# A change to a kernel

A Trainium2 kernel in Tile. Each change is traced through the code before it is run; then its result is given, and at the end why.

## The inputs

From the reference program:

~~~python
kernel_name = 'mk_prb_d2_jaxref_r4_18b752'
~~~

The reference program's inputs, by name, type and shape:

~~~text
L0_attn_x: float32 [8, 512, 256]
L0_attn_W_DKV: float32 [256, 64]
L0_attn_W_UK: float32 [64, 256]
L0_attn_W_UV: float32 [64, 256]
L0_attn_W_UQ: float32 [256, 256]
L0_attn_W_O: float32 [256, 256]
L0_ffn_w1_w: float32 [1024, 256]
L0_ffn_w1_s: float32 [1024]
L0_ffn_w2_w: float32 [1024, 256]
L0_ffn_w2_s: float32 [1024]
L0_ffn_h1_w: float32 [1024, 1024]
L0_ffn_h1_s: float32 [1024]
L0_ffn_h2_w: float32 [1024, 1024]
L0_ffn_h2_s: float32 [1024]
L0_ffn_w3_w: float32 [256, 1024]
L0_ffn_w3_s: float32 [256]
L1_attn_Wqkv: float32 [768, 256]
L1_attn_Wout: float32 [256, 256]
L1_attn_Wpos: float32 [16, 4]
L1_attn_coeffs: float32 [4, 101]
L1_ffn_controller: float32 [256, 16, 4]
L1_ffn_f1: float32 [256, 16, 4, 64]
L1_ffn_f2: float32 [16, 4, 64, 256]
L1_ffn_bias: float32 [16, 4, 64]
~~~

## The kernel

This version passes the check below. Parts that the changes do not touch are left out, as marked.

~~~python
from collections import deque
from contextlib import ExitStack
import numpy as np
import concourse.bass as bass
import concourse.tile as tile
from concourse import mybir
from concourse._compat import with_exitstack
from concourse.masks import make_identity
F32 = mybir.dt.float32
F32R = mybir.dt.float32r
I32 = mybir.dt.int32
BF16 = mybir.dt.bfloat16
# ... lines 13 to 15 left out
PSUM = bass.MemoryType.PSUM
DRAM = bass.MemoryType.DRAM
P = 128
B, S, D = 8, 512, 256
NT = B * S // P
TPB = S // P
H, HD = 16, 16
LAT = 64
HID = 1024
NO = HID // P
NTAP, NFILT, RES = 101, 4, 128
ES, ESZ, NE = 64, 64, 16
SKEW = 896
BIG = 1e30
# ... lines 30 to 44 stand in the diff
    idx = np.clip(np.round(dist * np.float32(RES - 1)).astype(np.int32), 0, RES - 1)
    at = idx[None, :] - np.arange(NTAP)[:, None]
    ramp = np.zeros((NTAP, 2 * S), np.float32)
    ramp[:, : 2 * S - 1] = np.where(at >= 0, proto[np.maximum(at, 0)], 0.0)
    return c, ramp
@with_exitstack
def block_kernel(ctx: ExitStack, tc: tile.TileContext, a: dict, out: bass.AP):
    nc = tc.nc
    cpool = ctx.enter_context(tc.tile_pool(name="const", bufs=1))
    dram = ctx.enter_context(tc.tile_pool(name="dram", bufs=1, space=DRAM))
    turn = [0]
    def evacuate(dst, src):
        turn[0] ^= 1
        if turn[0]:
            nc.vector.tensor_copy(dst, src)
# ... lines 60 to 68 stand in the diff
    x2d = dram.tile([B * S, D], F32, name="x2d")
    xnd = dram.tile([B * P, 2 * S], F32, name="xnd")
    cst = cpool.tile([P, C_ALL], F32, name="cst")
    nc.scalar.dma_start(cst, a["cst"])
    ident = cpool.tile([P, P], F32, name="ident")
    make_identity(nc, ident)
    def load_k(pool, name, width, eng, k=D):
        t = pool.tile([P, k // P, width], F32, name=name)
        eng.dma_start(t, a[name].rearrange("(k p) n -> p k n", p=P))
# ... lines 78 to 83 stand in the diff
    def norm_steps(layer, b, pool):
        for t in range(TPB):
# ... lines 86 to 108 stand in the diff
            pass
    def transpose_steps(srcs, dst, psum, tag, evacuate):
        for i in range(0, len(srcs), 2):
            ps = psum.tile([P, 2, 2, P], F32, tag=tag, name="xT_ps")
            for j in range(2):
                for d in range(2):
                    nc.tensor.transpose(ps[:, d, j, :], srcs[i + j][:, d * P : (d + 1) * P], ident)
            yield
            evacuate(
                dst[:, :, i * P : (i + 2) * P],
                ps.rearrange("p d j q -> p d (j q)"),
            )
# ... lines 121 to 133 stand in the diff
        mybir.EngineType.Activation,
# ... lines 135 to 148 stand in the diff
            self.work = pool("aw", 2)
            self.pts = pool("pts", 3)
            self.prp = pool("prep", 2)
            self.cnp = pool("cn", cn_bufs)
            self.stacks = []
            for i in range(stacks):
                qs = self.fixed.tile([P, 4, S], F32R, name=f"qs{i}")
                ks = self.fixed.tile([P, 4, S], F32R, name=f"ks{i}")
                self.stacks.append((qs, ks))
            self.vst = []
            for i in range(2 if causal else 1):
                self.vst.append(self.fixed.tile([P, 4, TPB, 4, 2 * HD], F32, name=f"vst{i}"))
            self.qd = {b: dram.tile([2 * D, S], F32, name=f"qd{int(causal)}{b}") for b in range(B)}
            self.kd = {b: dram.tile([2 * D, S], F32, name=f"kd{int(causal)}{b}") for b in range(B)}
            self.vd = {b: dram.tile([P, 4 * S], F32, name=f"vd{int(causal)}{b}") for b in range(B)}
# ... lines 164 to 169 stand in the diff
            nc.gpsimd.memset(ks[64:, :, :].bitcast(F32), 0.0)
# ... lines 171 to 178 stand in the diff
        def leave_v(self, b):
            nc.sync.dma_start(self.vd[b], self.vst[b % len(self.vst)].rearrange("p g j r e -> p (g j r e)"))
        def load(self, t):
            if t >= len(self.order):
                return
            b, g = self.order[t]
            if 0 < t < len(self.stacks):
                self.clear(t)
            qs, ks = self.stacks[t % len(self.stacks)]
            rows = slice(g * 8 * HD, (g + 1) * 8 * HD)
            q = self.qd[b][rows, :].rearrange("(r p) t -> p r t", p=2 * HD)
            k = self.kd[b][rows, :].rearrange("(r p) t -> p r t", p=2 * HD)
            for i in range(2):
                nc.sync.dma_start(qs[32 * i : 32 * i + 32].bitcast(F32), q)
            nc.sync.dma_start(ks[0:32].bitcast(F32), k)
            nc.sync.dma_start(ks[32:48].bitcast(F32), k[16:32])
            nc.sync.dma_start(ks[48:64].bitcast(F32), k[0:16])
            v = self.work.tile([P, TPB, 4, 2 * HD], F32, tag="v", name="v", bufs=len(self.stacks) + 1)
            nc.sync.dma_start(v.rearrange("p j r e -> p (j r e)"), self.vd[b][:, g * S : (g + 1) * S])
            least = self.work.tile([P, TPB, 4], F32, tag="least", name="least", bufs=3)
            self.jobs[t] = {"qs": qs, "ks": ks, "v": v, "least": least, "p": {}}
        def first(self, s, r):
            t, c = divmod(s, 4)
# ... lines 202 to 213 stand in the diff
                rhs=job["ks"][:ROW_M, r, :n],
                start=True,
                stop=True,
            )
            if self.causal:
                add = cst[:, C_CAUSAL + 384 - c * P : C_CAUSAL + S]
            else:
                add = self.bias_of(self.order[t][1], r, c)
            junk = self.work.tile([P, S], F32, tag="junk", name="junk")
            nc.vector.tensor_tensor_reduce(
                junk[:, :width], ps[:, :width], add, 1.0, 3e38, ALU.add, ALU.min, job["least"][:, c, r : r + 1]
            )
        def maxima(self, t):
            job = self.jobs[t]
            parts = self.work.tile([P, TPB, 2, 4], F32R, tag="parts", name="parts")
# ... lines 229 to 234 stand in the diff
                    ps[:, c * P : (c + 1) * P], parts[:, c].rearrange("p l r -> p (l r)").bitcast(F32), ident
                )
            yield True
            rows = self.work.tile([8, S], F32R, tag="rows", name="rows")
            nc.scalar.copy(rows, ps)
            for part in range(2):
                nc.sync.dma_start(
                    job["qs"][ROW_M + part : ROW_M + part + 1].bitcast(F32), rows[4 * part : 4 * part + 4, :].bitcast(F32)
                )
            yield
        def second(self, n, r):
            t, j = divmod(n, 4)
            job = self.jobs[t]
            lo = j * P if self.causal else 0
            base = min(lo, 256)
            if r == 0:
                job["p"][j] = self.pts.tile([P, 4, S], F32, tag="pt", name="pt")
            pt = job["p"][j]
            pair = base == 256
            if not pair or r % 2 == 0:
                job["t"] = self.ps_t.tile([P, S], F32, tag="t", name="t_ps")
            ps = job["t"]
            at = 256 * (1 - r % 2) if pair else 0
            nc.tensor.matmul(
                ps[:, base - at : S - at],
                lhsT=job["ks"][:, r, j * P : (j + 1) * P],
                rhs=job["qs"][:, r, base:],
# ... lines 262 to 264 left out
            if not self.causal:
                nc.vector.tensor_tensor(pt[:, r, :], ps, self.bias_of(self.order[t][1], r, j), ALU.add)
                nc.scalar.activation(pt[:, r, :], pt[:, r, :], AF.Exp, scale=-1.0)
            elif not pair:
                nc.scalar.activation(pt[:, r, lo:], ps[:, lo:], AF.Exp, scale=-1.0)
            elif r % 2:
                nc.scalar.activation(
                    pt[:, r - 1 : r + 1, lo:],
                    ps.rearrange("p (r q) -> p r q", r=2)[:, :, lo - 256 :],
# ... lines 274 to 276 left out
            if self.causal and r == 3:
                nc.gpsimd.affine_select(
                    out=pt[:, :, lo : lo + P],
                    in_=pt[:, :, lo : lo + P],
# ... lines 281 to 286 left out
        def weigh(self, n):
            t, j = divmod(n, 4)
            job = self.jobs[t]
            lo = j * P if self.causal else 0
            if j == 0:
                job["ctx"] = self.ps_c.tile([P, S], F32, tag="c", name="ctx_ps")
            for r in range(4):
                nc.tensor.matmul(
                    job["ctx"][32 * r : 32 * r + 32, lo:],
                    lhsT=job["v"][:, j, r, :],
                    rhs=job["p"][j][:, r, lo:],
                    start=(j == 0),
                    stop=(j == 3),
                )
        def finish(self, t):
            b, g = self.order[t]
            if g == 3 and self.fetch is not None:
                self.fetch(b)
            cx = self.work.tile([P, S], F32, tag="cx", name="cx")
# ... lines 306 to 311 stand in the diff
            yield True
            by_head = tp.rearrange("p c (r e) -> p c r e", e=2 * HD)
            inv = self.work.tile([P, TPB, 4], F32, tag="inv", name="inv")
            nc.vector.reciprocal(inv, by_head[:, :, :, HD])
            if b not in self.cn:
                self.cn[b] = self.cnp.tile([P, TPB, D], F32, tag="cn", name="cn")
            nc.vector.tensor_tensor(
                self.cn[b][:, :, g * 4 * HD : (g + 1) * 4 * HD].rearrange("p c (r e) -> p c r e", e=HD),
                by_head[:, :, :, :HD],
                inv.unsqueeze(3).to_broadcast([P, TPB, 4, HD]),
                ALU.mult,
            )
# ... lines 324 to 329 stand in the diff
                ps = self.ps_m.tile([P, S], F32, tag="m", name="ct_ps")
                for c in range(TPB):
                    nc.tensor.transpose(ps[:, c * P : (c + 1) * P], cn[:, c, d * P : (d + 1) * P], ident)
# ... lines 333 to 338 stand in the diff
                    for d in range(2):
                        nc.tensor.matmul(
                            ps[:, i, :],
                            lhsT=cnT[:, d, (c + i) * P : (c + i + 1) * P],
                            rhs=self.w_out[:, d, :],
                            start=(d == 0),
                            stop=(d == 1),
                        )
                yield True
                nc.vector.tensor_add(x[b][:, c : c + 2, :], x[b][:, c : c + 2, :], ps)
                yield
            self.done(b)
        def run(self, extra):
            jobs = len(self.order)
            behind, urgent, held = deque(), deque(), [None]
            def advance(queue, n=1):
                for _ in range(n):
                    while queue:
                        try:
                            next(queue[0])
                            break
                        except StopIteration:
                            queue.popleft()
            def close():
                while held[0] or urgent or behind:
                    queue = held[0] or urgent or behind
                    try:
                        held[0] = queue if next(queue[0]) else None
                        return
                    except StopIteration:
# ... lines 369 to 385 stand in the diff
                        self.first(s, r)
                    if 0 <= n < 4 * jobs:
                        self.second(n, r)
                    if r == self.late and 0 <= n - 1 < 4 * jobs:
                        self.weigh(n - 1)
# ... lines 391 to 409 stand in the diff
        scales = {}
        for name in ("s1", "s2", "sh1", "sh2"):
            scales[name] = wpool.tile([P, NO], F32, name=name)
            nc.gpsimd.dma_start(scales[name], a[name])
        s3 = wpool.tile([P, D], F32, name="s3")
        nc.gpsimd.dma_start(s3, a["s3"].partition_broadcast(P))
        ffw = (("w1T", D, HID), ("w2T", D, HID), ("h1T", HID, HID), ("h2T", HID, HID), ("w3T", HID, D))
        copied = {n: dram.tile([k, w], F32, name=f"{n}_c") for n, k, w in ffw}
        somed = dram.tile([P, 1], I32, name="somed")
        flag = wpool.tile([1, 1], I32, name="flag")
        def look_at_weights(pool):
            bits = pool.tile([P, HID], I32, name="bits")
# ... lines 422 to 434 stand in the diff
            some = pool.tile([P, 1], I32, name="some")
            nc.vector.tensor_single_scalar(bits, bits, 4095, ALU.bitwise_and)
            nc.vector.tensor_reduce(some, bits, AX.X, ALU.max)
            nc.sync.dma_start(somed, some)
            row = pool.tile([1, P], I32, name="row")
            nc.sync.dma_start(row, somed.rearrange("p o -> o p"))
            yield
            nc.vector.tensor_reduce(flag, row, AX.X, ALU.max)
            yield
        with ExitStack() as st:
            qkvw = st.enter_context(tc.tile_pool(name="qkvw", bufs=1))
            wdkv = load_k(qkvw, "wdkv", LAT, nc.scalar)
            wuq = load_k(qkvw, "wuq", D, nc.scalar)
            wuk = qkvw.tile([LAT, D], F32, name="wuk")
            nc.scalar.dma_start(wuk, a["wuk"])
# ... lines 450 to 456 stand in the diff
            nc.gpsimd.dma_start(coef, a["coeffs"])
            wpos = sp.tile([NFILT, H], F32, name="wpos")
            nc.gpsimd.dma_start(wpos, a["wposT"])
            def bias_by_distance():
                t_ps = att.ps_m.tile([NTAP, H], F32, tag="m", name="t_ps")
                nc.tensor.matmul(t_ps, lhsT=coef, rhs=wpos, start=True, stop=True)
                yield
                taps = sp.tile([NTAP, H], F32, name="taps")
                nc.vector.tensor_scalar_mul(taps, t_ps, -1.0)
                yield
                for i in range(2):
                    half = slice(i * S, (i + 1) * S)
                    ramp = sp.tile([NTAP, S], F32, tag="ramp", name="ramp")
                    nc.gpsimd.dma_start(ramp, a["ramp"][:, half])
                    vb_ps = att.ps_m.tile([H, S], F32, tag="m", name="vb_ps")
                    nc.tensor.matmul(vb_ps, lhsT=taps, rhs=ramp, start=True, stop=True)
                    yield
                    vb = sp.tile([H, S], F32, tag="vb", name="vb")
                    evacuate(vb, vb_ps)
                    nc.gpsimd.dma_start(vbias[:, half], vb)
# ... lines 477 to 494 stand in the diff
                ckv = pool.tile([LAT, S], F32, tag="ckv", name="ckv")
                yield
                evacuate(ckv, c_ps)
                yield
                yield from project(
                    pool, psum, "m", lambda k, m: wuq[:, k, m * P : (m + 1) * P], lambda k: xnT[:, k, :], 2, 2,
                    lambda m, ps: split(pool, ps, -(HD**-0.5), att.qd[b][2 * m * P : 2 * (m + 1) * P, :]),
                )
                yield from project(
                    pool, psum, "m", lambda k, m: wuk[:, m * P : (m + 1) * P], lambda k: ckv, 1, 2,
                    lambda m, ps: split(pool, ps, 1.0, att.kd[b][2 * m * P : 2 * (m + 1) * P, :]),
                )
                for t in range(0, TPB, 2):
                    v_ps = psum.tile([P, 2, D], F32, tag="m", name="v_ps")
                    for j in range(2):
                        nc.tensor.matmul(
                            v_ps[:, j, :], lhsT=ckv[:, (t + j) * P : (t + j + 1) * P], rhs=wuv, start=True, stop=True
                        )
                    yield
                    att.keep_v(b, t, v_ps)
                    yield
# ... lines 516 to 537 stand in the diff
                wp = st.enter_context(tc.tile_pool(name="ffm", bufs=1))
                xin = st.enter_context(tc.tile_pool(name="ffx", bufs=2))
                hid = st.enter_context(tc.tile_pool(name="hid", bufs=2))
                tmp = st.enter_context(tc.tile_pool(name="fft", bufs=2))
                ps_f = st.enter_context(tc.tile_pool(name="ps_f", bufs=6, space=PSUM))
                ps_o = st.enter_context(tc.tile_pool(name="ps_o", bufs=2, space=PSUM))
                xT = {}
                def fetch(b):
                    xT[b] = xin.tile([P, 2, S], F32, tag="xT", name="xT")
                    nc.sync.dma_start(xT[b].rearrange("p k n -> p (k n)"), xnd[b * P : (b + 1) * P, :])
                    fetch_x(xin, b, x1d)
                fetch(0)
                ws = {}
                for n, k, w in ffw:
                    ws[n] = wp.tile([P, k // P, w], WT, name=f"{n}_m")
                    src = (copied[n] if fast else a[n]).rearrange("(k p) n -> p k n", p=P)
                    dst = ws[n].bitcast(F32) if fast else ws[n]
                    for q in range(0, k // P, 2):
                        nc.sync.dma_start(dst[:, q : q + 2, :], src[:, q : q + 2, :])
                def parts(t, k, value):
# ... lines 558 to 560 left out
                    nc.vector.tensor_tensor(t[1][:, k, :], value, t[0][:, k, :].bitcast(F32), ALU.subtract)
# ... lines 562 to 565 left out
                def product(ps, pairs):
                    for i, (l, r) in enumerate(pairs):
                        nc.tensor.matmul(ps, lhsT=l, rhs=r, start=(i == 0), stop=(i == len(pairs) - 1))
                for b in range(B):
# ... lines 570 to 575 left out
                    if b + 1 < B:
# ... lines 577 to 580 left out
                    for o in range(NO):
                        cols = slice(o * P, (o + 1) * P)
                        gate = ps_f.tile([P, S], F32, tag="f", name="gate")
                        product(gate, [(ws["w1T"][:, k, cols], p[:, k, :]) for k in range(2) for p in xs])
                        val = ps_f.tile([P, S], F32, tag="f", name="val")
                        product(val, [(ws["w2T"][:, k, cols], p[:, k, :]) for k in range(2) for p in xs])
# ... lines 587 to 589 left out
                        nc.vector.scalar_tensor_tensor(hf, val, scales["s2"][:, o : o + 1], sg, ALU.mult, ALU.mult)
                        parts(ha, o, hf)
                    for w, sc in (("h1T", "sh1"), ("h2T", "sh2")):
                        hb = hidden(NO)
                        for o in range(NO):
                            cols = slice(o * P, (o + 1) * P)
                            ps = ps_f.tile([P, S], F32, tag="f", name="hid_ps")
                            product(ps, [(ws[w][:, k, cols], p[:, k, :]) for k in range(NO) for p in ha])
# ... lines 598 to 601 left out
                    for t in range(TPB):
                        rows = slice(t * P, (t + 1) * P)
                        ps = ps_o.tile([P, D], F32, tag="o", name="ffo")
                        product(ps, [(p[:, k, rows], ws["w3T"][:, k, :]) for k in range(NO) for p in ha])
                        y = tmp.tile([P, D], F32, tag="y", name="y")
                        nc.vector.tensor_mul(y, s3, ps)
                        nc.vector.tensor_add(x[b][:, t, :], x[b][:, t, :], y)
                    norm_stats(1, b, tmp)
                    leave_x(b, x2d)
        differ = nc.values_load(flag[0:1, 0:1], min_val=0, max_val=4095)
        with tc.If(differ == 0) as arm:
            feed_forward(True)
        with arm.Else():
            feed_forward(False)
    x3d = dram.tile([B * S, D], F32, name="x3d")
# ... lines 617 to 661 stand in the diff
                    psum,
                    "m",
                    lambda k, m: wqkv[:, k, kind * D + m * P : kind * D + (m + 1) * P],
                    lambda k: xt[:, k, :],
                    2,
                    2,
                    lambda m, ps: split(pool, ps, scale, dst[b][2 * m * P : 2 * (m + 1) * P, :]),
                )
            for t in range(0, TPB, 2):
                v_ps = psum.tile([P, 2, D], F32, tag="m", name="v_ps")
                for j in range(2):
                    for k in range(2):
                        nc.tensor.matmul(
                            v_ps[:, j, :],
                            lhsT=xt[:, k, (t + j) * P : (t + j + 1) * P],
                            rhs=wqkv[:, k, 2 * D : 3 * D],
                            start=(k == 0),
# ... lines 679 to 707 stand in the diff
    NG = 64
    TT = 8
    NQ = 4
    QS = ES // NQ
    with ExitStack() as st:
        fpool = st.enter_context(tc.tile_pool(name="experts", bufs=1))
        xpool = st.enter_context(tc.tile_pool(name="x", bufs=B))
        work = st.enter_context(tc.tile_pool(name="mw", bufs=2))
        one = st.enter_context(tc.tile_pool(name="mw1", bufs=1))
        ps_a = st.enter_context(tc.tile_pool(name="ps_a", bufs=2, space=PSUM))
        ps_b = st.enter_context(tc.tile_pool(name="ps_b", bufs=6, space=PSUM))
# ... lines 719 to 722 left out
        for qd in range(NQ):
# ... lines 724 to 727 left out
            f1.append(t1)
            t2 = fpool.tile([P, QS // 2, D], F32, tag=f"f2_{qd}", name=f"f2_{qd}")
# ... lines 730 to 732 left out
            f2.append(t2)
        def tok(ch, tt):
            return ch * 2 + tt // TPB, tt % TPB
        def route(ch):
            perm_ps = ps_a.tile([P, TT, ES], F32, tag="a", name="perm_ps")
            for i in range(2):
                xt = one.tile([P, 2, S], F32, tag="xt", name="xt")
                transpose_tiles([xn1[2 * ch + i][:, t, :] for t in range(TPB)], xt, ps_a, "a")
# ... lines 741 to 745 left out
                lg = work.tile([ES, S // NE, NE], F32, tag="lg", name="lg")
                nc.vector.tensor_tensor(
                    lg,
                    l_ps.rearrange("p (g t) -> p g t", t=NE),
                    cst[:ES, C_TIE : C_TIE + NE].unsqueeze(1).to_broadcast([ES, S // NE, NE]),
                    ALU.add,
                )
                top = work.tile([ES, S // NE], F32, tag="top", name="top")
                nc.vector.tensor_reduce(top, lg, AX.X, ALU.max)
                won = work.tile([ES, S // NE, NE], F32, tag="won", name="won")
# ... lines 756 to 759 left out
                for t in range(TPB):
                    nc.tensor.transpose(
                        perm_ps[:, i * TPB + t, :], wf[:, t * P : (t + 1) * P], ident[:ES, :ES]
                    )
            perm = work.tile([P, TT, ES], F32, tag="perm", name="perm")
            evacuate(perm, perm_ps)
            return perm
        def gather(ch, qd, perm):
            sel = work.tile([P, 2, QS, NG], F32, tag="sel", name="sel")
            permT = work.tile([P, TT, P], F32, tag="permT", name="permT")
            for t0 in range(0, TT, 4):
                pt_ps = ps_a.tile([P, 4, P], F32, tag="a", name="pmT_ps")
                for t1 in range(t0, t0 + 4, 2):
                    g_ps = ps_b.tile([P, 2, 2, P], F32, tag="b", name="g_ps")
                    for j in range(2):
                        tt = t1 + j
                        b, t = tok(ch, tt)
                        bd = work.tile([P, 8, QS], F32, tag="bd", name="bd", bufs=4)
                        nc.gpsimd.tensor_tensor(
                            bd,
                            perm[:, tt, qd * QS : (qd + 1) * QS].unsqueeze(1).to_broadcast([P, 8, QS]),
                            cst[:, C_GM : C_GM + 8].unsqueeze(2).to_broadcast([P, 8, QS]),
                            ALU.mult,
# ... lines 783 to 799 left out
        def up(qd, sel):
# ... lines 801 to 811 left out
            inner = work.tile([P, QS // 2, NG], F32, tag="inner", name="inner")
            for r in range(QS // 2):
                nc.scalar.activation(
# ... lines 815 to 817 left out
                    bias=fbias[:, qd * (QS // 2) + r : qd * (QS // 2) + r + 1],
                )
            return inner
        def combine(ch, qd, inner, permT):
            down = work.tile([P, 2, NG, QS], F32, tag="down", name="down")
            for d in range(2):
                d_ps = [ps_b.tile([P, QS // 2, NG], F32, tag="b", name="d_ps") for _ in range(2)]
# ... lines 825 to 838 left out
            for t1 in range(0, TT, 2):
                i_ps = ps_b.tile([P, 2, D], F32, tag="b", name="i_ps")
# ... lines 841 to 847 left out
                rows = work.tile([P, 2, D], F32, tag="rows", name="rows")
                evacuate(rows, i_ps)
                y_ps = ps_b.tile([P, 2, D], F32, tag="b", name="y_ps")
                for j in range(2):
                    nc.tensor.matmul(y_ps[:, j, :], lhsT=permT[:, t1 + j, :], rhs=rows[:, j, :], start=True, stop=True)
# ... lines 853 to 861 left out
        for b in range(B):
            xn1[b] = fpool.tile([P, TPB, D], F32, tag=f"xn{b}", name=f"xn1_{b}")
            nc.sync.dma_start(xn1[b], xn1d[b * S : (b + 1) * S, :].rearrange("(t p) d -> p t d", p=P))
            fetch_x(xpool, b, x3d)
        perms = {0: route(0)}
        sel, permT = gather(0, 0, perms[0])
        for i, (ch, qd) in enumerate(units):
# ... lines 869 to 876 left out
def kernel(**inputs):
    import concourse.bacc as _bacc
    from concourse.bass_utils import run_bass_kernel_spmd as _run
    i = {k: np.asarray(v) for k, v in inputs.items()}
    def columns(v):
        return v.reshape(-1, P).T
    cst, ramp = shape_constants()
    laid = {
        "x": i["L0_attn_x"].reshape(B * S, D),
# ... lines 886 to 889 left out
        "wo": i["L0_attn_W_O"],
# ... lines 891 to 904 left out
        "ctrl": i["L1_ffn_controller"].reshape(D, ES),
        "f1": i["L1_ffn_f1"].reshape(D, ES * ESZ),
        "f2": i["L1_ffn_f2"].reshape(ES * ESZ, D),
        "fbias": columns(i["L1_ffn_bias"].reshape(-1)),
        "cst": cst,
# ... lines 910 to 913 left out
    for name, v in laid.items():
        v = np.ascontiguousarray(v)
        arrays[f"in_{name}"] = v
        args[name] = nc.dram_tensor(f"in_{name}", v.shape, mybir.dt.from_np(v.dtype), kind="ExternalInput").ap()
    out = nc.dram_tensor("out_0", (B * S, D), F32, kind="ExternalOutput").ap()
# ... lines 919 to 921 left out
    return r.results[0]["out_0"].reshape(B, S, D)
~~~

## The check

Each version is built for the chip and then run in the instruction-level simulator with its race detector on. The run must end, and the outputs must be finite and agree with the reference within bounds. A version can fail by a data race, a semaphore race, a deadlock, NaN or inf, wrong values, a read of memory that it has not written, or a refusal by the build. The simulator fills memory that was never written with NaN and refuses most reads of bytes that still belong to an earlier tile. Tile gives a tile its slot at its first write; tiles of one tag take their slots in the order in which the code first writes them, while other ready work may be reordered; a deadlock over slots is found when the kernel is built.

## Change 1, to the kernel above

~~~diff
--- before.py
+++ after.py
@@ -30,15 +30,13 @@
 EPS = 1e-5
 C_GM = 0
 C_TIE = 8
-C_REV = 24
-C_CAUSAL = 152
-C_ALL = 664
+C_CAUSAL = 24
+C_ALL = 536
 def shape_constants():
     p = np.arange(P)
     c = np.zeros((P, C_ALL), np.float32)
     c[:, C_GM : C_GM + 8] = (p // NE)[:, None] == np.arange(8)[None, :]
     c[:, C_TIE : C_TIE + NE] = np.float32(1e-6) * (np.arange(NE, dtype=np.float32) * np.float32(1.0 / (NE - 1)))
-    c[:, C_REV : C_REV + P] = np.eye(P)[::-1]
     c[:, C_CAUSAL : C_CAUSAL + S] = np.where(np.arange(S)[None, :] - 384 > p[:, None], BIG, 0.0)
     proto = np.arange(RES, dtype=np.float32) * np.float32(1.0 / (RES - 1))
     dist = np.abs(np.arange(2 * S - 1) - (S - 1)).astype(np.float32) / np.float32(S - 1)
@@ -60,9 +58,9 @@
         else:
             nc.scalar.copy(dst, src)
     x = {}
-    def fetch_x(pool, b, src):
-        x[b] = pool.tile([P, TPB, D], F32, tag="x", name="x")
-        nc.sync.dma_start(x[b], src[b * S : (b + 1) * S, :].rearrange("(t p) d -> p t d", p=P))
+    def fetch_x(pool, b, src, tag="x", to=x):
+        to[b] = pool.tile([P, TPB, D], F32, tag=tag, name="x")
+        nc.sync.dma_start(to[b], src[b * S : (b + 1) * S, :].rearrange("(t p) d -> p t d", p=P))
     def leave_x(b, dst):
         nc.sync.dma_start(dst[b * S : (b + 1) * S, :].rearrange("(t p) d -> p t d", p=P), x[b])
     x1d = dram.tile([B * S, D], F32, name="x1d")
@@ -78,6 +76,8 @@
         return t
     mv = cpool.tile([P, 2, NT, 2], F32, name="mv")
     rstd = cpool.tile([P, 2, NT], F32, name="rstd")
+    power = cpool.tile([P, TPB], F32, name="power")
+    nc.gpsimd.memset(power, -0.5)
     def norm_stats(layer, b, pool):
         for _ in norm_steps(layer, b, pool):
             pass
@@ -86,23 +86,23 @@
             st = pool.tile([P, 6], F32, tag="bn", name="bn")
             nc.vector.bn_stats(st, x[b][:, t, :])
             nc.vector.bn_aggr(mv[:, layer, b * TPB + t, :], st)
+            if t % 2:
+                yield
         ve = pool.tile([P, TPB], F32, tag="ve", name="ve")
         nc.vector.tensor_scalar_add(ve, mv[:, layer, b * TPB : (b + 1) * TPB, 1], EPS)
-        sd = pool.tile([P, TPB], F32, tag="sd", name="sd")
-        yield
-        nc.scalar.activation(sd, ve, AF.Sqrt)
         yield
         r0 = pool.tile([P, TPB], F32, tag="r0", name="r0")
-        nc.vector.reciprocal(r0, sd)
+        nc.gpsimd.tensor_tensor(r0, ve, power, ALU.pow)
+        yield
         r2 = pool.tile([P, TPB], F32, tag="r2", name="r2")
         nc.vector.tensor_mul(r2, r0, r0)
         nc.vector.tensor_mul(r2, r2, ve)
         nc.vector.tensor_scalar(r2, r2, -0.5, 1.5, ALU.mult, ALU.add)
         nc.vector.tensor_mul(rstd[:, layer, b * TPB : (b + 1) * TPB], r0, r2)
-    def normalise(layer, b, t, dst):
+    def normalise(layer, b, t, dst, src=None):
         i = b * TPB + t
         nc.vector.tensor_scalar(
-            dst, x[b][:, t, :], mv[:, layer, i, 0:1], rstd[:, layer, i : i + 1], ALU.subtract, ALU.mult
+            dst, (x[b] if src is None else src)[:, t, :], mv[:, layer, i, 0:1], rstd[:, layer, i : i + 1], ALU.subtract, ALU.mult
         )
     def transpose_tiles(srcs, dst, psum, tag):
         for _ in transpose_steps(srcs, dst, psum, tag, evacuate):
@@ -121,13 +121,14 @@
             yield
     ROW_M = 96
     def split(pool, ps, scale, dst):
+        rows = dst.rearrange("(h l i) t -> l h i t", l=2, i=HD)
         hi = pool.tile([P, S], F32R, tag="hi", name="hi")
         nc.scalar.activation(hi, ps, AF.Copy, scale=scale)
+        nc.sync.dma_start(rows[0], hi.bitcast(F32))
+        yield
         lo = pool.tile([P, S], F32R, tag="lo", name="lo")
         nc.vector.scalar_tensor_tensor(lo, ps, scale, hi.bitcast(F32), ALU.mult, ALU.subtract)
-        rows = dst.rearrange("(h l i) t -> l h i t", l=2, i=HD)
-        for part, t in enumerate((hi, lo)):
-            nc.sync.dma_start(rows[part], t.bitcast(F32))
+        nc.sync.dma_start(rows[1], lo.bitcast(F32))
     ORDERED = {
         mybir.EngineType.PE,
         mybir.EngineType.DVE,
@@ -135,14 +136,17 @@
         mybir.EngineType.Pool,
         mybir.EngineType.SP,
     }
+    def pause():
+        for _ in range(2):
+            yield
     class Attention:
         def __init__(self, st, causal, order, lag, stacks, bias_of, w_out, fetch, done, cn_bufs):
             self.late = 3 if causal else 1
             self.causal, self.order, self.lag, self.bias_of = causal, order, lag, bias_of
             self.w_out, self.fetch, self.done = w_out, fetch, done
             pool = lambda name, bufs, **k: st.enter_context(tc.tile_pool(name=name, bufs=bufs, **k))
-            self.ps_s = pool("ps_s", 2, space=PSUM)
-            self.ps_t = pool("ps_t", 3, space=PSUM)
+            self.ps_s = pool("ps_s", 3 if causal else 2, space=PSUM)
+            self.ps_t = pool("ps_t", 2 if causal else 3, space=PSUM)
             self.ps_c = pool("ps_c", 1, space=PSUM)
             self.ps_m = pool("ps_m", 2, space=PSUM)
             self.fixed = pool("stacks", 1)
@@ -164,6 +168,7 @@
             self.jobs = {}
             self.cn = {}
             self.tasks = deque()
+            self.spare = deque()
         def clear(self, i):
             qs, ks = self.stacks[i]
             nc.gpsimd.memset(qs[64:, :, :].bitcast(F32), 0.0)
@@ -171,8 +176,8 @@
             nc.gpsimd.memset(ks[ROW_M : ROW_M + 2, :, :].bitcast(F32), -1.0)
             if i < len(self.vst):
                 nc.gpsimd.memset(self.vst[i], 1.0)
-        def keep_v(self, b, t, v_ps):
-            nc.vector.tensor_copy(
+        def keep_v(self, b, t, v_ps, copy=nc.vector.tensor_copy):
+            copy(
                 self.vst[b % len(self.vst)][:, :, t : t + 2, :, :HD].rearrange("p g j r e -> p j g r e"),
                 v_ps.rearrange("p j (g r e) -> p j g r e", g=4, e=HD),
             )
@@ -202,12 +207,7 @@
             job = self.jobs[t]
             width = (c + 1) * P if self.causal else S
             n = max(width, 256)
-            if n == 256:
-                if r % 2 == 0:
-                    job["s"] = self.ps_s.tile([P, S], F32, tag="s", name="s_ps")
-                ps = job["s"][:, r % 2 * n : r % 2 * n + n]
-            else:
-                ps = self.ps_s.tile([P, S], F32, tag="s", name="s_ps")
+            ps = self.ps_s.tile([P, S], F32, tag="s", name="s_ps")
             nc.tensor.matmul(
                 ps[:, :n],
                 lhsT=job["qs"][:ROW_M, r, c * P : (c + 1) * P],
@@ -229,6 +229,7 @@
             nc.vector.tensor_copy(parts[:, :, 0, :], job["least"])
             nc.vector.tensor_tensor(parts[:, :, 1, :], job["least"], parts[:, :, 0, :].bitcast(F32), ALU.subtract)
             yield
+            yield from pause()
             ps = self.ps_m.tile([8, S], F32, tag="m", name="m_ps")
             for c in range(TPB):
                 nc.tensor.transpose(
@@ -306,6 +307,7 @@
             nc.scalar.copy(cx, self.jobs[t]["ctx"])
             del self.jobs[t]
             yield
+            yield from pause()
             tp = self.ps_m.tile([P, TPB, P], F32, tag="m", name="tp_ps")
             for c in range(TPB):
                 nc.tensor.transpose(tp[:, c, :], cx[:, c * P : (c + 1) * P], ident)
@@ -324,6 +326,7 @@
             yield
             if g < 3:
                 return
+            yield from pause()
             cn = self.cn.pop(b)
             cnT = self.work.tile([P, 2, S], F32, tag="cnT", name="cnT", bufs=1)
             for d in range(2):
@@ -333,6 +336,7 @@
                 yield True
                 nc.scalar.copy(cnT[:, d, :], ps)
                 yield
+            yield from pause()
             for c in range(0, TPB, 2):
                 ps = self.ps_m.tile([P, 2, D], F32, tag="m", name="o_ps")
                 for i in range(2):
@@ -369,17 +373,18 @@
                         queue.popleft()
                         held[0] = None
             self.clear(0)
-            for task in extra(-1):
-                for _ in task:
-                    pass
+            extra(-1)
+            while self.tasks:
+                advance(self.tasks)
             self.load(0)
             for n in range(-self.lag, 4 * jobs + 1):
                 s = n + self.lag
                 if s < 4 * jobs and s % 4 == 0:
-                    while self.tasks:
-                        advance(self.tasks)
-                    self.tasks.extend(extra(s // 4))
-                if s < 4 * jobs and s % 4 == 2:
+                    extra(s // 4)
+                if s < 4 * jobs and s % 4 == (0 if self.causal else 2):
+                    if s // 4 % 4 == 3:
+                        while self.tasks:
+                            advance(self.tasks)
                     self.load(s // 4 + 1)
                 for r in range(4):
                     if s < 4 * jobs:
@@ -391,19 +396,21 @@
                         if n % 4 == 0:
                             behind.append(self.finish(n // 4 - 1))
                     close()
-                    advance(self.tasks)
+                    advance(self.tasks or self.spare)
                 if s < 4 * jobs and s % 4 == 3:
                     urgent.append(self.maxima(s // 4))
             while behind or urgent:
                 close()
+            while self.spare:
+                advance(self.spare)
     def project(pool, psum, tag, lhs_of, rhs_of, nk, n_chunks, keep):
         for m in range(n_chunks):
             ps = psum.tile([P, S], F32, tag=tag, name="proj_ps")
             for k in range(nk):
                 nc.tensor.matmul(ps, lhsT=lhs_of(k, m), rhs=rhs_of(k), start=(k == 0), stop=(k == nk - 1))
-            yield None
-            keep(m, ps)
-            yield None
+            yield
+            yield from keep(m, ps)
+            yield
     vbias = dram.tile([H, 2 * S], F32, name="vbias")
     with ExitStack() as layer0:
         wpool = layer0.enter_context(tc.tile_pool(name="ffw", bufs=1))
@@ -422,13 +429,14 @@
             nc.vector.memset(bits, 0)
             behind = None
             for n, k, w in ffw:
-                nc.sync.dma_start(copied[n], a[n])
                 rows = HID // w
                 for r in range(0, k // P, rows):
                     st = pool.tile([P, rows, w], F32, tag="st", name="st", bufs=2)
-                    nc.sync.dma_start(st, a[n][r * P : (r + rows) * P, :].rearrange("(k p) n -> p k n", p=P))
+                    at = slice(r * P, (r + rows) * P)
                     if behind is not None:
                         nc.vector.tensor_tensor(bits, bits, behind, ALU.bitwise_or)
+                    nc.sync.dma_start(st, a[n][at, :].rearrange("(k p) n -> p k n", p=P))
+                    nc.sync.dma_start(copied[n][at, :], a[n][at, :])
                     behind = st.rearrange("p k n -> p (k n)").bitcast(I32)
                     yield
             nc.vector.tensor_tensor(bits, bits, behind, ALU.bitwise_or)
@@ -450,7 +458,7 @@
             wuv = qkvw.tile([LAT, D], F32, name="wuv")
             nc.scalar.dma_start(wuv, a["wuv"])
             wo = load_k(qkvw, "wo", D, nc.scalar)
-            xpool = st.enter_context(tc.tile_pool(name="x0", bufs=3))
+            xpool = st.enter_context(tc.tile_pool(name="x0", bufs=4))
             sp = st.enter_context(tc.tile_pool(name="setup", bufs=1))
             looks = look_at_weights(sp)
             coef = sp.tile([NFILT, NTAP], F32, name="coef")
@@ -477,18 +485,18 @@
                     yield
             def prep0(b):
                 pool, psum = att.prp, att.ps_m
-                fetch_x(xpool, b, a["x"])
-                yield
                 yield from norm_steps(0, b, pool)
                 xn = [pool.tile([P, D], F32, tag="xn", name="xn", bufs=4) for _ in range(TPB)]
                 for t in range(TPB):
                     normalise(0, b, t, xn[t])
                     if t % 2:
                         yield
+                yield from pause()
                 xnT = pool.tile([P, 2, S], F32, tag="xnT", name="xnT")
                 for i in range(0, TPB, 2):
                     yield from transpose_steps(xn[i : i + 2], xnT[:, :, i * P : (i + 2) * P], psum, "m", evacuate)
                 nc.sync.dma_start(xnd[b * P : (b + 1) * P, :], xnT.rearrange("p k n -> p (k n)"))
+                yield from pause()
                 c_ps = psum.tile([LAT, S], F32, tag="m", name="c_ps")
                 for k in range(2):
                     nc.tensor.matmul(c_ps, lhsT=wdkv[:, k, :], rhs=xnT[:, k, :], start=(k == 0), stop=(k == 1))
@@ -516,22 +524,24 @@
                 att.leave_v(b)
             def extra0(t):
                 if t < 0:
-                    return [prep0(0)]
-                more = []
+                    fetch_x(xpool, 0, a["x"])
+                    fetch_x(xpool, 1, a["x"])
+                    att.tasks.append(prep0(0))
+                    return
                 if t % 4 == 0 and t // 4 + 1 < B:
-                    more.append(prep0(t // 4 + 1))
-                if t == 2:
-                    more.append(bias_by_distance())
+                    att.tasks.append(prep0(t // 4 + 1))
+                if t % 4 == 3 and t // 4 + 2 < B:
+                    fetch_x(xpool, t // 4 + 2, a["x"])
+                if t == 3:
+                    att.spare.append(bias_by_distance())
                 if t % 4:
-                    more.append(next(looks, None) for _ in range(1 + (t > 16)))
-                return more
+                    next(looks, None)
             att = Attention(
-                st, True, [(b, g) for b in range(B) for g in range(4)], 8, 4, None, wo, None, lambda b: leave_x(b, x1d), 2
+                st, True, [(b, g) for b in range(B) for g in range(4)], 7, 4, None, wo, None, lambda b: leave_x(b, x1d), 2
             )
             with tc.manual_schedule(engines=ORDERED):
                 att.run(extra0)
-                for _ in looks:
-                    raise RuntimeError("weights left unseen")
+                assert next(looks, None) is None
         def feed_forward(fast):
             WT = F32R if fast else F32
             with ExitStack() as st:
@@ -617,45 +627,32 @@
     xn1d = dram.tile([B * S, D], F32, name="xn1d")
     with ExitStack() as st:
         lpool = st.enter_context(tc.tile_pool(name="l1", bufs=1))
-        xpool = st.enter_context(tc.tile_pool(name="x1", bufs=2))
-        bpool = st.enter_context(tc.tile_pool(name="bias", bufs=2))
-        skp = st.enter_context(tc.tile_pool(name="skew", bufs=1))
+        xpool = st.enter_context(tc.tile_pool(name="x1", bufs=1))
+        bpool = st.enter_context(tc.tile_pool(name="bias", bufs=1))
         wqkv = load_k(lpool, "wqkvT", 3 * D, nc.scalar)
         wout = load_k(lpool, "woutT", D, nc.scalar)
         bias = {}
-        def build_bias(g):
-            bias[g] = []
-            for r in range(4):
-                h = 4 * g + r
-                sk = skp.tile([P, SKEW], F32, tag="sk", name="sk")
-                row = vbias[h : h + 1, 0:1]
-                nc.sync.dma_start(sk, bass.AP(row.tensor, row.offset, [[1, P], [1, SKEW]]))
-                t = bpool.tile([P, SKEW], F32, tag=f"bias{r}", name=f"bias{r}")
-                bias[g].append(t)
-                for i in range(2):
-                    cols = slice(i * (SKEW // 2), (i + 1) * (SKEW // 2))
-                    ps = att1.ps_m.tile([P, SKEW // 2], F32, tag="m", name="b_ps")
-                    nc.tensor.matmul(ps, lhsT=cst[:, C_REV : C_REV + P], rhs=sk[:, cols], start=True, stop=True)
-                    yield
-                    nc.scalar.copy(t[:, cols], ps)
-                    yield
+        def fetch_bias(g):
+            for h in range(4 * g, 4 * g + 4):
+                bias[h] = bpool.tile([P, SKEW], F32, name=f"bias{h}")
+                row = vbias[h : h + 1, P - 1 : P]
+                nc.sync.dma_start(bias[h], bass.AP(row.tensor, row.offset, [[-1, P], [1, SKEW]]))
         def prep1(b):
             pool, psum = att1.prp, att1.ps_m
-            fetch_x(xpool, b, x2d)
-            yield
-            yield
             xn = pool.tile([P, TPB, D], F32, tag="xn", name="xn", bufs=1)
             for t in range(TPB):
-                normalise(1, b, t, xn[:, t, :])
+                normalise(1, b, t, xn[:, t, :], x_in.pop(b) if t == TPB - 1 else x_in[b])
                 if t % 2:
                     yield
             nc.sync.dma_start(xn1d[b * S : (b + 1) * S, :].rearrange("(t p) d -> p t d", p=P), xn)
             yield
+            yield from pause()
             xt = pool.tile([P, 2, S], F32, tag="xt", name="xt", bufs=1)
             for i in range(0, TPB, 2):
                 yield from transpose_steps(
                     [xn[:, i + j, :] for j in range(2)], xt[:, :, i * P : (i + 2) * P], psum, "m", nc.scalar.copy
                 )
+            yield from pause()
             for kind, dst, scale in ((0, att1.qd, -(HD**-0.5)), (1, att1.kd, 1.0)):
                 yield from project(
                     pool,
@@ -679,29 +676,35 @@
                             stop=(k == 1),
                         )
                 yield
-                att1.keep_v(b, t, v_ps)
+                att1.keep_v(b, t, v_ps, nc.scalar.copy)
                 yield
             att1.leave_v(b)
+        x_in = {}
         def extra1(t):
             if t < 0:
-                return [prep1(0), build_bias(0), prep1(1)]
-            more = []
-            if t + 2 < B:
-                more.append(prep1(t + 2))
-            if t % B == 2 and t // B < 3:
-                more.append(build_bias(t // B + 1))
-            return more
+                fetch_x(xpool, 0, x2d, "in", x_in)
+                fetch_bias(0)
+                att1.tasks.append(prep1(0))
+                return
+            if t == 0:
+                fetch_x(xpool, 1, x2d, "in", x_in)
+            if t < 3:
+                fetch_bias(t + 1)
+            if t % 4 == 0 and t // 4 + 1 < B:
+                att1.tasks.append(prep1(t // 4 + 1))
+            if t % 4 == 3 and t // 4 + 2 < B:
+                fetch_x(xpool, t // 4 + 2, x2d, "in", x_in)
         att1 = Attention(
             st,
             False,
-            [(b, g) for g in range(4) for b in range(B)],
+            [(b, g) for b in range(B) for g in range(4)],
             6,
             3,
-            lambda g, r, c: bias[g][r][:, (TPB - 1 - c) * P : (TPB - 1 - c) * P + S],
+            lambda g, r, c: bias[4 * g + r][:, (TPB - 1 - c) * P : (TPB - 1 - c) * P + S],
             wout,
             lambda b: fetch_x(xpool, b, x2d),
             lambda b: leave_x(b, x3d),
-            B,
+            2,
         )
         with tc.manual_schedule(engines=ORDERED):
             att1.run(extra1)
~~~

### Trace

1. Hunks in order.
 - Constants: `C_REV` goes, `C_CAUSAL = 24`, `C_ALL = 536`.
 - `fetch_x` gains `tag` and `to`.
 - A `power` tile is memset to -0.5. `norm_steps` loses `sd` and uses a GpSimd `ALU.pow`. `normalise` gains `src`.
 - `split` becomes a generator with one yield.
 - `pause()` yields twice.
 - PSUM: causal `ps_s` 3 and `ps_t` 2. `self.spare` is new and `keep_v` takes a copy function.
 - `first` always takes a whole "s" tile.
 - `maxima` gains one pause and `finish` gains three.
 - `run`: `extra` now appends tasks itself, and causal `load` moves to `s % 4 == 0`.
 - `project` uses `yield from keep`.
 - `look_at_weights` copies per slice. `x0` gets 4 bufs. `extra0` is rewritten and lag goes 8 to 7.
 - Layer 1: 16 bias tiles are fetched by a step of -1, jobs run batch-major, and cn bufs go 8 to 2.

2. Constants. Columns 24..535 hold the causal mask, and 24+512=536. The only reader of `C_REV` printed was `build_bias`, which is removed. The slice `C_CAUSAL + 384 - c*P : C_CAUSAL + S` keeps width (c+1)*128. This is consistent.

3. Norm. `power` is written once before any `norm_steps`. Both `tensor_tensor` inputs are SBUF [128,4] fp32, so GpSimd touches no PSUM. r0 = ve^-0.5, and the Newton step 1.5 - 0.5*r0²*ve matches. `st` is rewritten per t under tag "bn", which is ordinary rotation.

4. PSUM banks. Causal 3+2+1+2=8, non-causal 2+3+1+2=8. "s" tiles are [128,512] fp32, one bank each, and `ps[:, :n]` has n from 256 to 512. Nothing is exceeded.

5. SBUF in layer 0, bytes per partition:
 - const: 2144+512+512+256+32=3456
 - ffw: 128+1024+32=1184
 - qkvw: 512+2048+1024+1024+2048=6656
 - x0: 16384
 - setup: 416+64+4096+8192+32+512+64+2048+2048=17472
 - stacks: 65536+16384=81920
 - aw: 10240+192+4096+256+4096+4096+128+4096=27200
 - pts: 24576
 - prep: 256+4096+8192+4096+4096+4096=24832
 - cn: 8192

 The sum is 211872. The usable size is about 208 KiB (the Trainium skill, SBUF: 224 KiB less 16 KiB scratch). It fits by about 1,000.

6. SBUF in layer 1: const 3456, weights 8192, x1 "x"+"in" 8192, bias 16*3584=57344, stacks 49152+8192, aw 25152, pts 24576, prep 16384, cn 8192. The sum is 208832, which fits.

7. Bias read. The old path gave out[p,j] = sk[127-p,j] = vbias[h,127-p+j]. The new AP starts at element 127 with partition step -1 and gives the same element. The range is 0 to 127+895=1022, under 1024. The values are equal. The Trainium skill does not say how a negative DRAM step is treated.

8. Stack reuse at lag 7. At s=4t, `load(t+1)` overwrites stack (t+1)%4, last used by job t-3. Its last `second` was n=4t-9, issued at s=4t-2. That read precedes the load in the code.

9. Does `maxima` still emit its row DMAs before `second` reads them? Its yields are parts, pause, pause, True, rows: five. `maxima(t)` is appended at the end of s=4t+3, and `second(4t)` comes at s=4t+7 in layer 0. That leaves 12 `close()` calls, 8 in layer 1. Being urgent, it is served first except behind a held item. It arrives in time.

10. Now `finish`, which must issue `nc.scalar.copy(cx, self.jobs[t]["ctx"])` before the next job writes "c", since `self.ps_c = pool("ps_c", 1, ...)` has one slot. For g=3 the yields are: cx 1, pause 2, tp 1, multiply 1 (5 so far), pause 2, d loop 4, pause 2, c loop 4. The total is 17. Each `close()` runs one `next` and returns, so a pause consumes a call. There are 16 calls per job and `maxima` takes 5, leaving 11. The old code needed 11 for g=3, with 3 taken by `maxima` and 13 left. Does the new backlog reach the next job's context?

11. Run by hand in layer 0, lag 7. Jobs 0 to 2 have g<3 and need 5 calls each, so `behind` empties.
 - s=23, n=16, r=3: `weigh(15)`, `finish(3)` appended, close: y1. `maxima(5)` is appended at step end.
 - s=24: four closes go to `maxima`, y1 to y4, the last held.
 - s=25: r0 `maxima` y5; r1 StopIteration, then `finish(3)` y2; r2 y3; r3 y4.
 - s=26: y5 to y8.
 - s=27, n=20: y9, y10, y11. At r=3 `weigh(19)` completes job 4's ctx and `finish(4)` is appended. Close serves the queue head, still `finish(3)`: y12.
 - s=28, n=21: r0 to r2 close on `maxima(6)`. At r=3 `weigh(20)` has j=0, so `job["ctx"] = self.ps_c.tile(...)` is made for job 5 and its matmul writes it.

 No copy of job 4's ctx to `cx` has been issued at that point.

12. Where does that copy come? s=28 r3 and s=29 r0 finish `maxima(6)`. Then `finish(3)` takes y13, y14, y15 at s=29 and y16, y17 at s=30 r0, r1. At s=30 r2 it stops, and `finish(4)` issues `nc.scalar.copy(cx, ...)`.

13. Can the scheduler move the copy ahead? `manual_schedule(engines=ORDERED)` lists PE and Activation. On PE, `weigh(20)` waits for the one "c" slot, released only after the ScalarE copy of job 4's ctx. On ScalarE, that copy stands behind the Exp activations of `second(22)` at s=29. Those read `t_ps` matmuls that PE issues after `weigh(20)`. So PE waits for ScalarE and ScalarE waits for PE. The Trainium skill (PSUM) gives ScalarE as strict FIFO with matmuls in program order, so the queues do not break the cycle either.

14. Remaining places. `split` under `yield from keep(m, ps)` keeps `ps` alive over one yield. For x in layer 1, `fetch(b)` in `finish` waits for the previous `leave_x` on the single "x" slot. That is issued earlier only if the preceding g=3 `finish` is done; they share one queue, so it is. Layer 1 has the same 11-call budget against 17 yields, so the "c" shortage would recur there.

15. Weighing. Arithmetic, bias addressing, bank count and space close. The pauses make `finish` of a g=3 job outlast its period, so job 5's first context matmul is issued before job 4's context is read, with one slot. The cycle holds on every permitted schedule and is met first, while slots are given at build. The forecast is a deadlock.

Verdict before the run: it deadlocks (chance of passing: 6 in 100).

### Result

The version deadlocked.

~~~text
DeadlockException: Deadlock detected!
Tile ctx_ps_1537 (needed by I-1538, InstMatmult from kernel.py::295) is waiting for a slot of tag 'c' of pool 'ps_c' (bufs=1); all of that tag's slots are held by ctx_ps_1361.
If the tiles on a line above must be live at the same time, raise bufs= for their tag or give some of them another tag.
  line 922, in kernel: with tile.TileContext(nc) as tc:
~~~

## Trying a fix

Steps 10 to 13 found it: ctx_ps_1537 is job 5's context, ctx_ps_1361 job 4's, in the one slot of 'c'. A repair can issue the copy into `cx` before the next context matmul. Doing so where `finish` is queued keeps every pause and serves both layers.

~~~diff
--- before.py
+++ after.py
@@ -396,4 +396,5 @@
                         if n % 4 == 0:
                             behind.append(self.finish(n // 4 - 1))
+                            next(behind[-1])
                     close()
                     advance(self.tasks or self.spare)
~~~

The copy now follows the last context matmul directly, whatever the queue holds. Four jobs then ask 28 calls of the 44 left by `maxima`, so the backlog drains, and two `cx` slots suffice. The early step touches no "m" tile, so a held item is undisturbed. Open risks were hidden by the deadlock: the step of -1 over `vbias` and `ALU.pow` on GpSimd. They weigh less than the cure. Chance of passing: 77 in 100.

The patched version was refused by the build.

~~~text
ValueError: I-13683: neuron-cc cannot compile the DMA traced at kernel.py:640. Its source access pattern on vbias_74 is [[-1, 128], [1, 896]] ([step, count] in elements, after Bass reshaped it to match the other side), starting at element 127. Dim 0 has a step of -1, and only a later dim may step backwards through DRAM. Issue one DMA for each step of dim 0, or copy in forward order and reorder afterwards (a matmul with a flipped identity reverses the partitions of finite values).
  line 925, in kernel: r = _run(nc, [arrays], core_ids=[0])
~~~

### A second try, on top of the first

The slot deadlock is gone; a fault that it hid now shows. The message names `vbias_74` read as [[-1, 128], [1, 896]] from element 127. That is `fetch_bias`, set off by the change's line with `[[-1, P], [1, SKEW]]`: partition p takes elements 127-p to 1022-p, so dim 0 steps backwards, and only a later dim may. All 16 heads go through this line. A repair must deliver the same elements with a forward dim 0. One DMA per partition and head would be 2048. Instead one DRAM-to-DRAM copy takes the heads as dim 0, step 2 * S, and the backward step as dim 1; each head then loads forwards. This keeps the bias off TensorE and needs no flipped identity.

~~~diff
--- before.py
+++ after.py
@@ -634,9 +634,14 @@
         wout = load_k(lpool, "woutT", D, nc.scalar)
         bias = {}
+        skewed = dram.tile([H * P, SKEW], F32, name="skewed")
+        row = vbias[0:1, P - 1 : P]
+        nc.sync.dma_start(
+            skewed.rearrange("(h p) n -> h p n", p=P),
+            bass.AP(row.tensor, row.offset, [[2 * S, H], [-1, P], [1, SKEW]]),
+        )
         def fetch_bias(g):
             for h in range(4 * g, 4 * g + 4):
                 bias[h] = bpool.tile([P, SKEW], F32, name=f"bias{h}")
-                row = vbias[h : h + 1, P - 1 : P]
-                nc.sync.dma_start(bias[h], bass.AP(row.tensor, row.offset, [[-1, P], [1, SKEW]]))
+                nc.sync.dma_start(bias[h], skewed[h * P : (h + 1) * P, :])
         def prep1(b):
             pool, psum = att1.prp, att1.ps_m
~~~

Head h, row p, column j of `skewed` is vbias[h, 127-p+j], the value the refused DMA meant. The read spans elements 0 to 16382 of 16384. Dim 0 has step 1024, and the copy is 2048 runs of 896 elements, under the limit per engine. SBUF does not change. The risks are how the build and Tile's tracking treat the backward dim 1, and anything that only simulation shows, such as `ALU.pow`. The message permits the form, which weighs most. Chance of passing: 80 in 100.

The patched version passed the check.

The run confirms that both faults are cured for the check; the patched version was not run on a chip. Each context copy is issued before the next job's `weigh`. The patch gives up the direct bias load: every head now waits for one staging copy. "keeps the bias off TensorE" is too wide: `bias_by_distance` keeps its matmuls, and just the flipped-identity ones are gone.

## Why change 1 failed

Tile holds a slot until the last access to its tile, here the copy into `cx`, and `manual_schedule(engines=ORDERED)` keeps on each engine the order in which the code issues the work. Before the change, 13 calls left after `maxima` covered the 11 yields of a g=3 `finish`.

The second rule comes from the build's message: dim 0 of a DRAM source may not step backwards, a later dim may. The old `sk` load stepped forwards, and a matmul with the `C_REV` columns reversed the partitions.

On a chip. The build stops while the instructions are being ordered, so no program exists and nothing reaches a chip.

The trace in hindsight. Steps 10 to 13 decided it, and they hold when recounted. So do the sums 211872 and 208832 and the bias range 0 to 1022.

Step 14's recurrence in layer 1 also recounts: `weigh(20)` at n=21, r=1 precedes the copy at r=3. It was not run; the patched version lacks it because both layers share `run`.

Step 7 has the elements right, yet step 15 counts bias addressing as closed, and the build refused that access pattern once the deadlock was gone. Step 3's `ALU.pow` ran in the patched version and passed.

To carry over. When yields are added to a generator served a fixed number of times per job, recount its worst job against the calls left over. Check that the read freeing a single-slot PSUM tile is still issued before the next job's first write. For a DMA access pattern, check the form as well as the elements: equal values do not make a backward dim 0 legal.
